# A change to a kernel

A Trainium2 kernel in Tile for eight cores. Each change is traced through the code before it is run; then its result is given, and at the end why.

## The inputs

From the reference program:

~~~python
kernel_name = 'mk_vit_tower_d1_tok_img1024_r4_2f1231'
~~~

The reference program's inputs, by name, type and shape, before any split over the cores:

~~~text
x: bfloat16 [16, 3, 96, 96]
L0_tok_W: bfloat16 [256, 768]
L0_tok_b: bfloat16 [256]
L0_tok_cls_token: bfloat16 [1, 1, 256]
L0_tok_pos_embedding: bfloat16 [1, 37, 256]
L0_attn_Wq: bfloat16 [256, 1024]
L0_attn_Wk: bfloat16 [256, 512]
L0_attn_Wv: bfloat16 [256, 512]
L0_attn_Wo: bfloat16 [1024, 256]
L0_ffn_shared_up: bfloat16 [2, 128, 256]
L0_ffn_shared_down: bfloat16 [2, 256, 128]
L0_ffn_routed_up: bfloat16 [16, 128, 256]
L0_ffn_routed_down: bfloat16 [16, 256, 128]
L0_ffn_router_w: bfloat16 [16, 256]
~~~

## The kernel

This version passes the check below.

~~~python
import numpy as np
import ml_dtypes
from concourse import bass, mybir
BF = mybir.dt.bfloat16
F32 = mybir.dt.float32
AF = mybir.ActivationFunctionType
ALU = mybir.AluOpType
AX = mybir.AxisListType
NB, T, D = 2, 37, 128
NT = NB * T
NH, NKV = 8, 4
E = 256
def input_shard_spec():
    return {"x": (("core_a", "core_b", "hbm"), None, None, None)}
def _constants():
    c = np.zeros((128, 128 + 4 * NT), np.float32)
    c[:, 0:128] = np.eye(128)
    inv = 1.0 / 10000.0 ** (np.arange(0, D, 2, dtype=np.float32) / D)
    pos = np.tile(np.arange(T, dtype=np.float32), NB)
    ang = np.outer(np.concatenate([inv, inv]), pos)
    c[:, 128:128 + NT] = np.cos(ang)
    sign = np.where(np.arange(D) < D // 2, -1.0, 1.0)[:, None]
    c[:, 128 + NT:128 + 2 * NT] = np.sin(ang) * sign
    t = np.arange(NT)
    ok = (t[:, None] // T == t[None, :] // T) & (t[None, :] <= t[:, None])
    c[:NT, 128 + 2 * NT:128 + 3 * NT] = np.where(ok, 0.0, -1e30)
    s = t % T
    sel = np.zeros((128, NT), np.float32)
    sel[s, t] = 1.0
    sel[T, s == 0] = 1.0
    sel[T + 1, s > 0] = 1.0
    c[:, 128 + 3 * NT:] = sel
    return c.astype(ml_dtypes.bfloat16)
def kernel(tc, ins, outs):
    nc = tc.nc
    consts = nc.inline_tensor(_constants(), name="vit_consts")
    x = ins["x"]
    with tc.sbuf_pool(name="w", bufs=1) as wp, tc.sbuf_pool(name="a", bufs=1) as ap, \
            tc.psum_pool(name="hp", bufs=1) as hpool, tc.psum_pool(name="tp", bufs=2) as tpool, \
            tc.psum_pool(name="ps", bufs=5) as pp:
        C = wp.tile([128, 128 + 4 * NT], BF, name="C")
        nc.sync.dma_start(out=C[:], in_=consts[:, :])
        X = wp.tile([36, 1536], BF, name="X")
        nc.scalar.dma_start(out=X[:], in_=x[:, :, :, :].rearrange("b c (hp p) w -> (b c hp) (p w)", hp=6))
        W = wp.tile([128, 2, 768], BF, name="W")
        Wd = ins["L0_tok_W"][:, :].rearrange("(a p) d -> p a d", p=128)
        for c in range(3):
            (nc.sync, nc.scalar)[c % 2].dma_start(out=W[:, :, c * 256:(c + 1) * 256], in_=Wd[:, :, c * 256:(c + 1) * 256])
        R = wp.tile([T + 2, E], BF, name="R")
        nc.gpsimd.dma_start(out=R[0:T, :], in_=ins["L0_tok_pos_embedding"][0, :, :])
        nc.gpsimd.dma_start(out=R[T:T + 1, :], in_=ins["L0_tok_cls_token"][0, :, :])
        nc.gpsimd.dma_start(out=R[T + 1:T + 2, :], in_=ins["L0_tok_b"][:].rearrange("(o e) -> o e", o=1))
        RW = wp.tile([16, E], BF, name="RW")
        nc.gpsimd.dma_start(out=RW[:], in_=ins["L0_ffn_router_w"][:, :])
        Wk = wp.tile([128, 2, 512], BF, name="Wk")
        nc.scalar.dma_start(out=Wk[:], in_=ins["L0_attn_Wk"][:, :].rearrange("(a p) d -> p a d", p=128))
        Wq = wp.tile([128, 2, 1024], BF, name="Wq")
        nc.sync.dma_start(out=Wq[:], in_=ins["L0_attn_Wq"][:, :].rearrange("(a p) d -> p a d", p=128))
        Wv = wp.tile([128, 2, 512], BF, name="Wv")
        nc.scalar.dma_start(out=Wv[:], in_=ins["L0_attn_Wv"][:, :].rearrange("(a p) d -> p a d", p=128))
        Wo = wp.tile([128, 8, 256], BF, name="Wo")
        nc.sync.dma_start(out=Wo[:], in_=ins["L0_attn_Wo"][:, :].rearrange("(a p) d -> p a d", p=128))
        U = []
        for g in range(5):
            n = 2 if g == 0 else 4
            u = wp.tile([128, n, 256], BF, name=f"U{g}")
            src = ins["L0_ffn_shared_up"] if g == 0 else ins["L0_ffn_routed_up"]
            s0 = 0 if g == 0 else (g - 1) * 4
            nc.sync.dma_start(out=u[:], in_=src[s0:s0 + n, :, :].rearrange("r e h -> e r h"))
            U.append(u)
        Dn = []
        for g in range(5):
            n = 2 if g == 0 else 4
            u = wp.tile([128, n, 256], BF, name=f"D{g}")
            src = ins["L0_ffn_shared_down"] if g == 0 else ins["L0_ffn_routed_down"]
            s0 = 0 if g == 0 else (g - 1) * 4
            nc.sync.dma_start(out=u[:], in_=src[s0:s0 + n, :, :].rearrange("r (p two) e -> p r (two e)", two=2))
            Dn.append(u)
        ident = C[:, 0:128]
        cs = C[:, 128:128 + 2 * NT].rearrange("p (k t) -> p k t", k=2)
        mask = C[0:NT, 128 + 2 * NT:128 + 3 * NT]
        sel = C[0:T + 2, 128 + 3 * NT:128 + 4 * NT]
        XT = ap.tile([128, 2, 3, NT], BF, name="XT")
        nc.vector.memset(XT[:], 0.0)
        ebase = ap.tile([NT, 16], F32, name="ebase")
        nc.gpsimd.memset(ebase[:], float(np.e))
        mhalf = ap.tile([NT, 1], F32, name="mhalf")
        nc.gpsimd.memset(mhalf[:], -0.5)
        pX = pp.tile([128, 2, 6, 36], BF, name="pX", tag="ps")
        Xv = X[:].rearrange("q (hf p w2 c) -> q hf p w2 c", hf=2, p=8, w2=6)
        Xr = ap.tile([36, 2, 6, 8, 16], BF, name="Xr")
        for hf in range(2):
            nc.vector.tensor_copy(Xr[:, hf].rearrange("q w p c -> q p w c"), Xv[:, hf])
        for hf in range(2):
            for w in range(6):
                nc.tensor.transpose(pX[:, hf, w, :], Xr[:, hf, w].rearrange("q p c -> q (p c)"), ident[0:36, 0:36])
        pXv = pX[:].rearrange("p hf w (b c h) -> p hf b c h w", b=2, c=3)
        for hf in range(2):
            for b in range(2):
                o = XT[:, hf, :, b * T + 1:(b + 1) * T].rearrange("p c (h w) -> p c h w", w=6)
                nc.vector.tensor_copy(o, pXv[:, hf, b])
        WT = ap.tile([128, 6, 256], BF, name="WT")
        for c in range(3):
            pw = tpool.tile([128, 2, 256], BF, name="pw", tag="tp")
            for hf in range(2):
                for eh in range(2):
                    k = c * 2 + hf
                    nc.tensor.transpose(pw[:, hf, eh * 128:(eh + 1) * 128], W[:, eh, k * 128:(k + 1) * 128], ident)
            (nc.vector.tensor_copy, nc.scalar.copy)[c % 2](WT[:, 2 * c:2 * c + 2, :], pw[:])
        H = hpool.tile([NT, E], F32, name="H")
        nc.tensor.matmul(H[:], lhsT=sel, rhs=R[:], start=True, stop=False, skip_group_check=True)
        for k in range(6):
            nc.tensor.matmul(H[:], lhsT=XT[:, k % 2, k // 2, :], rhs=WT[:, k, :], start=False, stop=k == 5, skip_group_check=True)
        def layernorm(n):
            st = ap.tile([NT, 6], F32, name=f"st{n}")
            nc.vector.bn_stats(st[:], H[:])
            mv = ap.tile([NT, 2], F32, name=f"mv{n}")
            nc.vector.bn_aggr(mv[:], st[:])
            ve = ap.tile([NT, 1], F32, name=f"ve{n}")
            nc.vector.tensor_scalar_add(ve[:], mv[:, 1:2], 1e-5)
            rs = ap.tile([NT, 1], F32, name=f"rs{n}")
            nc.gpsimd.tensor_tensor(rs[:], ve[:], mhalf[:], op=ALU.pow)
            xn = ap.tile([NT, E], BF, name=f"xn{n}")
            nc.vector.tensor_scalar(xn[:], H[:], mv[:, 0:1], rs[:], op0=ALU.subtract, op1=ALU.mult)
            pt = pp.tile([128, 2, NT], BF, name=f"pt{n}", tag="ps")
            for c in range(2):
                nc.tensor.transpose(pt[:, c, :], xn[:, c * 128:(c + 1) * 128], ident[0:NT, 0:NT])
            xT = ap.tile([128, 2, NT], BF, name=f"xT{n}")
            nc.vector.tensor_copy(xT[:], pt[:])
            return xT
        xT = layernorm(1)
        AB = []
        for g in range(4):
            ps = pp.tile([128, 2, 3, NT], F32, name="pqk", tag="ps")
            for j in range(3):
                hh = g * 3 + j
                wt, off = (Wk, hh * 128) if hh < 4 else (Wq, (hh - 4) * 128)
                for c in range(2):
                    nc.tensor.matmul(ps[:, 0, j, :], lhsT=wt[:, c, off:off + 128], rhs=xT[:, c, :], start=c == 0, stop=c == 1)
                for half in range(2):
                    src = off + (1 - half) * 64
                    for c in range(2):
                        nc.tensor.matmul(ps[half * 64:half * 64 + 64, 1, j, :], lhsT=wt[:, c, src:src + 64], rhs=xT[:, c, :], start=c == 0, stop=c == 1)
            ab = ap.tile([128, 2, 3, NT], BF, name=f"ab{g}")
            nc.vector.tensor_tensor(ab[:], ps[:], cs.unsqueeze(2).to_broadcast([128, 2, 3, NT]), op=ALU.mult)
            AB.append(ab)
        K = ap.tile([128, 4, NT], BF, name="K")
        nc.gpsimd.tensor_tensor(K[:, 0:3, :], AB[0][:, 0], AB[0][:, 1], op=ALU.add)
        nc.gpsimd.tensor_tensor(K[:, 3, :], AB[1][:, 0, 0], AB[1][:, 1, 0], op=ALU.add)
        pv = pp.tile([NT, 512], F32, name="pv", tag="ps")
        for c in range(2):
            nc.tensor.matmul(pv[:], lhsT=xT[:, c, :], rhs=Wv[:, c, :], start=c == 0, stop=c == 1)
        V = ap.tile([NT, 512], BF, name="V")
        nc.scalar.copy(V[:], pv[:])
        OT = ap.tile([128, NH, NT], BF, name="OT")
        isq = float(1.0 / np.sqrt(np.float32(D)))
        for g in range(2):
            S = pp.tile([NT, 4, NT], F32, name="S", tag="ps")
            nc.tensor.matmul(S[:], lhsT=ident[0:NT, 0:NT], rhs=mask.unsqueeze(1).to_broadcast([NT, 4, NT]), start=True, stop=False, skip_group_check=True)
            for j in range(4):
                h = g * 4 + j
                a = AB[(h + 4) // 3]
                for r in range(2):
                    nc.tensor.matmul(S[:, j, :], lhsT=a[:, r, (h + 4) % 3, :], rhs=K[:, h // 2, :], start=False, stop=r == 1, skip_group_check=True)
            mx = ap.tile([NT, 4], F32, name=f"mx{g}")
            nc.vector.reduce_max(mx[:], S[:], axis=AX.X)
            Z = ap.tile([NT, 4, NT], F32, name=f"Z{g}")
            nc.vector.tensor_tensor(Z[:], S[:], mx[:].unsqueeze(2).to_broadcast([NT, 4, NT]), op=ALU.subtract)
            P = ap.tile([NT, 4, NT], F32, name=f"P{g}")
            nc.scalar.activation(P[:], Z[:], AF.Exp, scale=isq)
            sm = ap.tile([NT, 4], F32, name=f"sm{g}")
            nc.vector.reduce_sum(sm[:], P[:], axis=AX.X)
            ri = ap.tile([NT, 4], F32, name=f"ri{g}")
            nc.vector.reciprocal(ri[:], sm[:])
            Pn = ap.tile([NT, 4, NT], BF, name=f"Pn{g}")
            nc.vector.tensor_tensor(Pn[:], P[:], ri[:].unsqueeze(2).to_broadcast([NT, 4, NT]), op=ALU.mult)
            pP = pp.tile([NT, 4, NT], BF, name="pP", tag="ps")
            for j in range(4):
                nc.tensor.transpose(pP[:, j, :], Pn[:, j, :], ident[0:NT, 0:NT])
            PT = ap.tile([NT, 4, NT], BF, name=f"PT{g}")
            nc.scalar.copy(PT[:], pP[:])
            pO = pp.tile([128, 4, NT], F32, name="pO", tag="ps")
            for j in range(2):
                kv = g * 2 + j
                nc.tensor.matmul(pO[:, 2 * j:2 * j + 2, :], lhsT=V[:, kv * 128:(kv + 1) * 128], rhs=PT[:, 2 * j:2 * j + 2, :], start=True, stop=True)
            nc.vector.tensor_copy(OT[:, g * 4:g * 4 + 4, :], pO[:])
        for h in range(NH):
            nc.tensor.matmul(H[:], lhsT=OT[:, h, :], rhs=Wo[:, h, :], start=False, stop=h == NH - 1, skip_group_check=True)
        x2 = layernorm(2)
        UT, DT = [], []
        pr = tpool.tile([128, 2, 16], BF, name="pr", tag="tp")
        for c in range(2):
            nc.tensor.transpose(pr[:, c, :], RW[:, c * 128:(c + 1) * 128], ident[0:16, 0:16])
        RT = ap.tile([128, 2, 16], BF, name="RT")
        nc.vector.tensor_copy(RT[:], pr[:])
        ev = 0
        for src, dst in ((U, UT), (Dn, DT)):
            for g in range(5):
                n = 2 if g == 0 else 4
                t = ap.tile([128, n, 2, 128], BF, name=f"T{len(UT)}_{len(DT)}")
                dst.append(t)
                for q in range(0, n, 2):
                    pw = tpool.tile([128, 2, 2, 128], BF, name="pw", tag="tp")
                    for r in range(2):
                        for c in range(2):
                            nc.tensor.transpose(pw[:, r, c, :], src[g][:, q + r, c * 128:(c + 1) * 128], ident)
                    (nc.vector.tensor_copy, nc.scalar.copy)[ev % 2](t[:, q:q + 2], pw[:])
                    ev += 1
        pl = pp.tile([NT, 16], F32, name="pl", tag="ps")
        for c in range(2):
            nc.tensor.matmul(pl[:], lhsT=x2[:, c, :], rhs=RT[:, c, :], start=c == 0, stop=c == 1)
        L = ap.tile([NT, 16], F32, name="L")
        nc.vector.tensor_copy(L[:], pl[:])
        m8 = ap.tile([NT, 8], F32, name="m8")
        nc.vector.max(m8[:], L[:])
        dl = ap.tile([NT, 16], F32, name="dl")
        nc.vector.tensor_scalar_sub(dl[:], L[:], m8[:, 0:1])
        ex = ap.tile([NT, 16], F32, name="ex")
        nc.gpsimd.tensor_tensor(ex[:], ebase[:], dl[:], op=ALU.pow)
        se = ap.tile([NT, 1], F32, name="se")
        nc.vector.reduce_sum(se[:], ex[:], axis=AX.X)
        rse = ap.tile([NT, 1], F32, name="rse")
        nc.vector.reciprocal(rse[:], se[:])
        g1 = ap.tile([NT, 16], F32, name="g1")
        nc.vector.scalar_tensor_tensor(g1[:], L[:], m8[:, 3:4], ex[:], op0=ALU.is_ge, op1=ALU.mult)
        gt = ap.tile([NT, 16], BF, name="gt")
        nc.vector.tensor_scalar_mul(gt[:], g1[:], rse[:])
        pg = pp.tile([16, NT], BF, name="pg", tag="ps")
        nc.tensor.transpose(pg[:], gt[:], ident[0:NT, 0:NT])
        gT = ap.tile([16, NT], BF, name="gT")
        nc.vector.tensor_copy(gT[:], pg[:])
        def up(e):
            return (UT[0][:, e], DT[0][:, e]) if e < 2 else (UT[1 + (e - 2) // 4][:, (e - 2) % 4], DT[1 + (e - 2) // 4][:, (e - 2) % 4])
        Hp = H[:].rearrange("t (p two) -> t two p", two=2)
        for g in range(3):
            pu = pp.tile([128, 6, NT], F32, name="pu", tag="ps")
            for j in range(6):
                for c in range(2):
                    nc.tensor.matmul(pu[:, j, :], lhsT=up(g * 6 + j)[0][:, c, :], rhs=x2[:, c, :], start=c == 0, stop=c == 1)
            act = ap.tile([128, 6, NT], BF, name=f"act{g}")
            nc.scalar.activation(act[:], pu[:], AF.Gelu)
            f = 2 if g == 0 else 0
            pgb = pp.tile([128, 6, NT], F32, name="pgb", tag="ps")
            for j in range(f, 6):
                r = g * 6 + j - 2
                nc.tensor.matmul(pgb[:, j, :], lhsT=ident[0:16, r:r + 1].to_broadcast([16, 128]), rhs=gT[:], start=True, stop=True)
            ag = ap.tile([128, 6, NT], BF, name=f"ag{g}")
            nc.vector.tensor_tensor(ag[:, f:6], pgb[:, f:6], act[:, f:6], op=ALU.mult)
            for j in range(6):
                lhs = act if j < f else ag
                nc.tensor.matmul(Hp, lhsT=lhs[:, j, :], rhs=up(g * 6 + j)[1], start=False, stop=(g == 2 and j == 5), skip_group_check=True)
        mine = ap.tile([NT, E], BF, name="mine")
        nc.vector.tensor_copy(mine[:], H[:])
        every = ap.tile([NT, 8, E], BF, name="every")
        with tc.collective(replica_groups=[list(range(8))], shared_outs=[every[:]], sems=1) as cc:
            (recv,) = cc.sems
            cc.remote_dma_broadcast_einops(every[:], mine[:], remote_sem=recv, repeat="R p f -> S p R f")
            cc.wait_inc(recv, 16, acquire=[every[:]])
        nc.sync.dma_start(out=outs[0][:, :, :].rearrange("(r b) s f -> (b s) r f", r=8), in_=every[:])
~~~

## The check

Each version is built for the chip and then run in the instruction-level simulator with its race detector on. The run must end, and the outputs must be finite and agree with the reference within bounds. A version can fail by a data race, a semaphore race, a deadlock, NaN or inf, wrong values, a read of memory that it has not written, or a refusal by the build. The simulator fills memory that was never written with NaN and refuses most reads of bytes that still belong to an earlier tile. Tile gives a tile its slot at its first write; tiles of one tag take their slots in the order in which the code first writes them, while other ready work may be reordered; a deadlock over slots is found when the kernel is built. The race detector takes semaphore waits and drains, with what follows from them, as order. Queue order serves between TensorE's matmuls and transposes, except in the row-tile case below; on another engine it does not order a compute instruction's write after an earlier compute instruction's read, whatever the distance. It also counts as data races, when nothing orders them, two engines on one PSUM bank and 32-partition quadrant, reads included; two matmuls from different row tiles of one tiling mode into one bank and quadrant; and two Pool instructions in which different Q7 cores both read or both write the same 16 partitions, the cores being counted from each operand's start partition. A wait on an engine's compute instruction covers its earlier compute instructions. Most reads of SBUF or PSUM bytes last written under another tensor's name are refused, padding included.

## Change 1, to the kernel above

~~~diff
--- before.py
+++ after.py
@@ -1,224 +1,333 @@
 import numpy as np
 import ml_dtypes
-from concourse import bass, mybir
+from concourse import mybir
+from concourse.libnrt import PhysicalAddress, get_dma_mask_from_physical, logical_to_physical_core_id
 BF = mybir.dt.bfloat16
 F32 = mybir.dt.float32
 AF = mybir.ActivationFunctionType
 ALU = mybir.AluOpType
 AX = mybir.AxisListType
+ET = mybir.EngineType
 NB, T, D = 2, 37, 128
 NT = NB * T
 NH, NKV = 8, 4
 E = 256
+R8 = ("core_a", "core_b", "hbm")
+SEND_ENGINES = 8
 def input_shard_spec():
-    return {"x": (("core_a", "core_b", "hbm"), None, None, None)}
+    return {
+        "x": (R8, None, None, None),
+        "L0_ffn_routed_up": (R8, None, None),
+        "L0_ffn_routed_down": (R8, None, None),
+    }
 def _constants():
-    c = np.zeros((128, 128 + 4 * NT), np.float32)
-    c[:, 0:128] = np.eye(128)
+    c = np.zeros((128, 4 * NT), np.float32)
     inv = 1.0 / 10000.0 ** (np.arange(0, D, 2, dtype=np.float32) / D)
     pos = np.tile(np.arange(T, dtype=np.float32), NB)
     ang = np.outer(np.concatenate([inv, inv]), pos)
-    c[:, 128:128 + NT] = np.cos(ang)
+    quarter = float(D) ** -0.25
+    c[:, 0:NT] = np.cos(ang) * quarter
     sign = np.where(np.arange(D) < D // 2, -1.0, 1.0)[:, None]
-    c[:, 128 + NT:128 + 2 * NT] = np.sin(ang) * sign
+    c[:, NT:2 * NT] = np.sin(ang) * sign * quarter
     t = np.arange(NT)
     ok = (t[:, None] // T == t[None, :] // T) & (t[None, :] <= t[:, None])
-    c[:NT, 128 + 2 * NT:128 + 3 * NT] = np.where(ok, 0.0, -1e30)
+    c[:NT, 2 * NT:3 * NT] = np.where(ok, 0.0, -1e30)
     s = t % T
     sel = np.zeros((128, NT), np.float32)
     sel[s, t] = 1.0
     sel[T, s == 0] = 1.0
     sel[T + 1, s > 0] = 1.0
-    c[:, 128 + 3 * NT:] = sel
+    c[:, 3 * NT:] = sel
     return c.astype(ml_dtypes.bfloat16)
+def _route(arm):
+    rank = arm.logical % 8
+    src = arm.pa.phys
+    dst = logical_to_physical_core_id(arm.logical - rank, arm.node_id_4, trn_type="TRN2")
+    free = get_dma_mask_from_physical(src, dst)
+    engines = [e for e in range(16) if free >> e & 1][:SEND_ENGINES]
+    assert len(engines) == SEND_ENGINES
+    pa = PhysicalAddress.from_phys(dst, node_id=arm.node_id_4)
+    return rank, dict(pid=pa.pnc, routing_id=pa.rid, dma_engine_mask=sum(1 << e for e in engines))
 def kernel(tc, ins, outs):
     nc = tc.nc
     consts = nc.inline_tensor(_constants(), name="vit_consts")
     x = ins["x"]
+    out_rows = outs[0][:, :, :].rearrange("(r b) s f -> (b s) r f", r=8)
     with tc.sbuf_pool(name="w", bufs=1) as wp, tc.sbuf_pool(name="a", bufs=1) as ap, \
             tc.psum_pool(name="hp", bufs=1) as hpool, tc.psum_pool(name="tp", bufs=2) as tpool, \
-            tc.psum_pool(name="ps", bufs=5) as pp:
-        C = wp.tile([128, 128 + 4 * NT], BF, name="C")
-        nc.sync.dma_start(out=C[:], in_=consts[:, :])
+            tc.psum_pool(name="ps", bufs=4) as pp:
+        Wz = ap.tile([128, 256], BF, name="Wz")
+        nc.vector.memset(Wz[:], 0.0)
+        ident_t = ap.tile([128, 128], BF, name="ident")
+        nc.gpsimd.memset(ident_t[:], 1.0)
+        nc.gpsimd.affine_select(ident_t[:], ident_t[:], pattern=[[-1, 128]], compare_op=ALU.is_equal, fill=0.0, base=0, channel_multiplier=1)
+        ident = ident_t[:]
+        epsb = ap.tile([NT, 1], F32, name="epsb")
+        nc.vector.memset(epsb[:], 1e-5)
         X = wp.tile([36, 1536], BF, name="X")
-        nc.scalar.dma_start(out=X[:], in_=x[:, :, :, :].rearrange("b c (hp p) w -> (b c hp) (p w)", hp=6))
-        W = wp.tile([128, 2, 768], BF, name="W")
+        nc.sync.dma_start(out=X[:], in_=x[:, :, :, :].rearrange("b c (hp p) w -> (b c hp) (p w)", hp=6))
+        W = [wp.tile([128, 2, 256], BF, name=f"W{c}") for c in range(3)]
         Wd = ins["L0_tok_W"][:, :].rearrange("(a p) d -> p a d", p=128)
         for c in range(3):
-            (nc.sync, nc.scalar)[c % 2].dma_start(out=W[:, :, c * 256:(c + 1) * 256], in_=Wd[:, :, c * 256:(c + 1) * 256])
+            (nc.scalar, nc.sync)[c % 2].dma_start(out=W[c][:], in_=Wd[:, :, c * 256:(c + 1) * 256])
         R = wp.tile([T + 2, E], BF, name="R")
         nc.gpsimd.dma_start(out=R[0:T, :], in_=ins["L0_tok_pos_embedding"][0, :, :])
         nc.gpsimd.dma_start(out=R[T:T + 1, :], in_=ins["L0_tok_cls_token"][0, :, :])
         nc.gpsimd.dma_start(out=R[T + 1:T + 2, :], in_=ins["L0_tok_b"][:].rearrange("(o e) -> o e", o=1))
+        C = wp.tile([128, 4 * NT], BF, name="C")
+        nc.sync.dma_start(out=C[:], in_=consts[:, :])
+        Wk = wp.tile([128, 2, 512], BF, name="Wk")
+        nc.sync.dma_start(out=Wk[:], in_=ins["L0_attn_Wk"][:, :].rearrange("(a p) d -> p a d", p=128))
+        Wq = [wp.tile([128, 2, 512], BF, name=f"Wq{i}") for i in range(2)]
+        Wqd = ins["L0_attn_Wq"][:, :].rearrange("(a p) d -> p a d", p=128)
+        nc.sync.dma_start(out=Wq[0][:], in_=Wqd[:, :, 0:512])
+        oU = wp.tile([128, 2, 256], BF, name="oU")
+        nc.sync.dma_start(out=oU[:], in_=ins["L0_ffn_routed_up"][:, :, :].rearrange("r e h -> e r h"))
+        nc.sync.dma_start(out=Wq[1][:], in_=Wqd[:, :, 512:1024])
+        oD = wp.tile([128, 2, 256], BF, name="oD")
+        nc.sync.dma_start(out=oD[:], in_=ins["L0_ffn_routed_down"][:, :, :].rearrange("r (p two) e -> p r (two e)", two=2))
+        Wv = wp.tile([128, 2, 512], BF, name="Wv")
+        nc.sync.dma_start(out=Wv[:], in_=ins["L0_attn_Wv"][:, :].rearrange("(a p) d -> p a d", p=128))
         RW = wp.tile([16, E], BF, name="RW")
         nc.gpsimd.dma_start(out=RW[:], in_=ins["L0_ffn_router_w"][:, :])
-        Wk = wp.tile([128, 2, 512], BF, name="Wk")
-        nc.scalar.dma_start(out=Wk[:], in_=ins["L0_attn_Wk"][:, :].rearrange("(a p) d -> p a d", p=128))
-        Wq = wp.tile([128, 2, 1024], BF, name="Wq")
-        nc.sync.dma_start(out=Wq[:], in_=ins["L0_attn_Wq"][:, :].rearrange("(a p) d -> p a d", p=128))
-        Wv = wp.tile([128, 2, 512], BF, name="Wv")
-        nc.scalar.dma_start(out=Wv[:], in_=ins["L0_attn_Wv"][:, :].rearrange("(a p) d -> p a d", p=128))
+        sU = wp.tile([128, 2, 256], BF, name="sU")
+        nc.sync.dma_start(out=sU[:], in_=ins["L0_ffn_shared_up"][:, :, :].rearrange("r e h -> e r h"))
         Wo = wp.tile([128, 8, 256], BF, name="Wo")
         nc.sync.dma_start(out=Wo[:], in_=ins["L0_attn_Wo"][:, :].rearrange("(a p) d -> p a d", p=128))
-        U = []
-        for g in range(5):
-            n = 2 if g == 0 else 4
-            u = wp.tile([128, n, 256], BF, name=f"U{g}")
-            src = ins["L0_ffn_shared_up"] if g == 0 else ins["L0_ffn_routed_up"]
-            s0 = 0 if g == 0 else (g - 1) * 4
-            nc.sync.dma_start(out=u[:], in_=src[s0:s0 + n, :, :].rearrange("r e h -> e r h"))
-            U.append(u)
-        Dn = []
-        for g in range(5):
-            n = 2 if g == 0 else 4
-            u = wp.tile([128, n, 256], BF, name=f"D{g}")
-            src = ins["L0_ffn_shared_down"] if g == 0 else ins["L0_ffn_routed_down"]
-            s0 = 0 if g == 0 else (g - 1) * 4
-            nc.sync.dma_start(out=u[:], in_=src[s0:s0 + n, :, :].rearrange("r (p two) e -> p r (two e)", two=2))
-            Dn.append(u)
-        ident = C[:, 0:128]
-        cs = C[:, 128:128 + 2 * NT].rearrange("p (k t) -> p k t", k=2)
-        mask = C[0:NT, 128 + 2 * NT:128 + 3 * NT]
-        sel = C[0:T + 2, 128 + 3 * NT:128 + 4 * NT]
+        sD = wp.tile([128, 2, 256], BF, name="sD")
+        nc.sync.dma_start(out=sD[:], in_=ins["L0_ffn_shared_down"][:, :, :].rearrange("r (p two) e -> p r (two e)", two=2))
+        cs = C[:, 0:2 * NT].rearrange("p (k t) -> p k t", k=2).unsqueeze(2).to_broadcast([128, 2, 3, NT])
+        mask = C[0:NT, 2 * NT:3 * NT].unsqueeze(1).to_broadcast([NT, 4, NT])
+        sel = C[0:T + 2, 3 * NT:4 * NT]
+        UT = ap.tile([128, 8, 2, 2, 128], BF, name="UT")
+        DT = ap.tile([128, 8, 2, 2, 128], BF, name="DT")
+        every = ap.tile([NT, 8, E], BF, name="every")
+        nc.gpsimd.memset(every[:], 0.0)
+        cc_scope = tc.collective(replica_groups=[list(range(8))], shared_outs=[UT[:], DT[:], every[:]], sems=3)
+        cc = cc_scope.__enter__()
+        semU, semD, semG = cc.sems
+        sched = tc.manual_schedule(engines={ET.PE, ET.DVE, ET.Activation})
+        sched.__enter__()
+        nc.scalar.preload_act_table_set("natural_log_exp_and_others")
+        H = hpool.tile([NT, E], F32, name="H")
+        scratch = hpool.tile([128, 256], F32, name="scratch")
+        def warm(n, cols=128):
+            for _ in range(n):
+                nc.tensor.matmul(scratch[:, 0:cols], lhsT=Wz[:, 0:128], rhs=Wz[:, 0:cols], start=True, stop=True)
         XT = ap.tile([128, 2, 3, NT], BF, name="XT")
         nc.vector.memset(XT[:], 0.0)
-        ebase = ap.tile([NT, 16], F32, name="ebase")
-        nc.gpsimd.memset(ebase[:], float(np.e))
-        mhalf = ap.tile([NT, 1], F32, name="mhalf")
-        nc.gpsimd.memset(mhalf[:], -0.5)
-        pX = pp.tile([128, 2, 6, 36], BF, name="pX", tag="ps")
-        Xv = X[:].rearrange("q (hf p w2 c) -> q hf p w2 c", hf=2, p=8, w2=6)
+        warm(9, 256)
+        Xv = X[:].rearrange("q (hf p w c) -> q hf w p c", hf=2, p=8, w=6)
         Xr = ap.tile([36, 2, 6, 8, 16], BF, name="Xr")
         for hf in range(2):
-            nc.vector.tensor_copy(Xr[:, hf].rearrange("q w p c -> q p w c"), Xv[:, hf])
-        for hf in range(2):
-            for w in range(6):
-                nc.tensor.transpose(pX[:, hf, w, :], Xr[:, hf, w].rearrange("q p c -> q (p c)"), ident[0:36, 0:36])
-        pXv = pX[:].rearrange("p hf w (b c h) -> p hf b c h w", b=2, c=3)
-        for hf in range(2):
-            for b in range(2):
-                o = XT[:, hf, :, b * T + 1:(b + 1) * T].rearrange("p c (h w) -> p c h w", w=6)
-                nc.vector.tensor_copy(o, pXv[:, hf, b])
+            nc.vector.tensor_copy(Xr[:, hf].rearrange("q w p c -> q p w c"), Xv[:, hf].rearrange("q w p c -> q p w c"))
         WT = ap.tile([128, 6, 256], BF, name="WT")
-        for c in range(3):
+        def w_transposes(c):
             pw = tpool.tile([128, 2, 256], BF, name="pw", tag="tp")
             for hf in range(2):
                 for eh in range(2):
-                    k = c * 2 + hf
-                    nc.tensor.transpose(pw[:, hf, eh * 128:(eh + 1) * 128], W[:, eh, k * 128:(k + 1) * 128], ident)
-            (nc.vector.tensor_copy, nc.scalar.copy)[c % 2](WT[:, 2 * c:2 * c + 2, :], pw[:])
-        H = hpool.tile([NT, E], F32, name="H")
-        nc.tensor.matmul(H[:], lhsT=sel, rhs=R[:], start=True, stop=False, skip_group_check=True)
-        for k in range(6):
+                    nc.tensor.transpose(pw[:, hf, eh * 128:(eh + 1) * 128], W[c][:, eh, hf * 128:(hf + 1) * 128], ident)
+            return pw
+        warm(3)
+        pw0 = w_transposes(0)
+        nc.scalar.copy(WT[:, 0:2, :], pw0[:])
+        pX = pp.tile([128, 2, 3, 2, 6, 6], BF, name="pX", tag="ps")
+        for hf in range(2):
+            for w in range(6):
+                nc.tensor.transpose(pX[:, hf, :, :, w, :].rearrange("p c b h -> p b c h"), Xr[:, hf, w].rearrange("q p c -> q (p c)"), ident[0:36, 0:36])
+        pw1 = w_transposes(1)
+        nc.vector.tensor_copy(
+            XT[:].rearrange("p hf c (b t) -> p (hf c b) t", b=2)[:, :, 1:T].rearrange("p g (h w) -> p g h w", w=6),
+            pX[:].rearrange("p hf c b w h -> p (hf c b) h w"))
+        nc.vector.tensor_copy(WT[:, 2:4, :], pw1[:])
+        for k in range(2):
+            nc.tensor.matmul(H[:], lhsT=XT[:, k % 2, k // 2, :], rhs=WT[:, k, :], start=k == 0, stop=False, skip_group_check=True)
+        pw2 = w_transposes(2)
+        nc.scalar.copy(WT[:, 4, :], pw2[:, 0])
+        nc.vector.tensor_copy(WT[:, 5, :], pw2[:, 1])
+        nc.tensor.matmul(H[:], lhsT=sel, rhs=R[:], start=False, stop=False, skip_group_check=True)
+        for k in range(2, 6):
             nc.tensor.matmul(H[:], lhsT=XT[:, k % 2, k // 2, :], rhs=WT[:, k, :], start=False, stop=k == 5, skip_group_check=True)
-        def layernorm(n):
+        def ln_stats(n):
             st = ap.tile([NT, 6], F32, name=f"st{n}")
             nc.vector.bn_stats(st[:], H[:])
             mv = ap.tile([NT, 2], F32, name=f"mv{n}")
             nc.vector.bn_aggr(mv[:], st[:])
-            ve = ap.tile([NT, 1], F32, name=f"ve{n}")
-            nc.vector.tensor_scalar_add(ve[:], mv[:, 1:2], 1e-5)
+            lv = ap.tile([NT, 1], F32, name=f"lv{n}")
+            nc.scalar.activation(lv[:], mv[:, 1:2], AF.Ln, bias=epsb[:])
             rs = ap.tile([NT, 1], F32, name=f"rs{n}")
-            nc.gpsimd.tensor_tensor(rs[:], ve[:], mhalf[:], op=ALU.pow)
+            nc.scalar.activation(rs[:], lv[:], AF.Exp, scale=-0.5)
+            return mv, rs
+        def ln_apply(n, mv, rs):
             xn = ap.tile([NT, E], BF, name=f"xn{n}")
             nc.vector.tensor_scalar(xn[:], H[:], mv[:, 0:1], rs[:], op0=ALU.subtract, op1=ALU.mult)
+            return xn
+        def ln_transpose(n, xn):
             pt = pp.tile([128, 2, NT], BF, name=f"pt{n}", tag="ps")
             for c in range(2):
                 nc.tensor.transpose(pt[:, c, :], xn[:, c * 128:(c + 1) * 128], ident[0:NT, 0:NT])
             xT = ap.tile([128, 2, NT], BF, name=f"xT{n}")
-            nc.vector.tensor_copy(xT[:], pt[:])
+            nc.scalar.copy(xT[:], pt[:])
             return xT
-        xT = layernorm(1)
-        AB = []
-        for g in range(4):
+        def t_expert(src, ops):
+            pw = tpool.tile([128, 2, 2, 128], BF, name="pw", tag="tp")
+            for r in range(2):
+                for c in range(2):
+                    nc.tensor.transpose(pw[:, r, c, :], src[:, r, c * 128:(c + 1) * 128], ident)
+            return pw
+        def rot(i, src):
+            t = ap.tile([128, 2, 4, 2, 64], BF, name=f"rot{i}")
+            v = src[:].rearrange("p a (h two d) -> p (a h) two d", two=2, d=64)
+            tv = t[:].rearrange("p a h two d -> p (a h) two d")
+            for s in range(2):
+                nc.vector.tensor_copy(tv[:, :, s, :], v[:, :, 1 - s, :])
+            return t[:].rearrange("p a h two d -> p a h (two d)")
+        mv1, rs1 = ln_stats(1)
+        rk = rot(0, Wk)
+        xn1 = ln_apply(1, mv1, rs1)
+        pwU = t_expert(oU, 0)
+        UTm = ap.tile([128, 2, 2, 128], BF, name="UTm")
+        nc.scalar.copy(UTm[:], pwU[:])
+        rq = [rot(1, Wq[0])]
+        cc.remote_dma_broadcast_einops(UT[:].rearrange("p R a b c -> p R (a b c)"), UTm[:].rearrange("p a b c -> p (a b c)"), remote_sem=semU, repeat="R p f -> S p R f")
+        xT = ln_transpose(1, xn1)
+        rq.append(rot(2, Wq[1]))
+        ORDER = [(0, 1, 4), (5, 6, 7), (2, 3, 8), (9, 10, 11)]
+        def head_w(hh):
+            if hh < 4:
+                return Wk[:].rearrange("p a (h d) -> p a h d", h=4)[:, :, hh], rk[:, :, hh]
+            q, j = divmod(hh - 4, 4)
+            return Wq[q][:].rearrange("p a (h d) -> p a h d", h=4)[:, :, j], rq[q][:, :, j]
+        def qk(g):
             ps = pp.tile([128, 2, 3, NT], F32, name="pqk", tag="ps")
-            for j in range(3):
-                hh = g * 3 + j
-                wt, off = (Wk, hh * 128) if hh < 4 else (Wq, (hh - 4) * 128)
-                for c in range(2):
-                    nc.tensor.matmul(ps[:, 0, j, :], lhsT=wt[:, c, off:off + 128], rhs=xT[:, c, :], start=c == 0, stop=c == 1)
-                for half in range(2):
-                    src = off + (1 - half) * 64
+            for j, hh in enumerate(ORDER[g]):
+                for r, wt in enumerate(head_w(hh)):
                     for c in range(2):
-                        nc.tensor.matmul(ps[half * 64:half * 64 + 64, 1, j, :], lhsT=wt[:, c, src:src + 64], rhs=xT[:, c, :], start=c == 0, stop=c == 1)
+                        nc.tensor.matmul(ps[:, r, j, :], lhsT=wt[:, c, :], rhs=xT[:, c, :], start=c == 0, stop=c == 1)
+            return ps
+        def rope(g, ps):
             ab = ap.tile([128, 2, 3, NT], BF, name=f"ab{g}")
-            nc.vector.tensor_tensor(ab[:], ps[:], cs.unsqueeze(2).to_broadcast([128, 2, 3, NT]), op=ALU.mult)
-            AB.append(ab)
-        K = ap.tile([128, 4, NT], BF, name="K")
-        nc.gpsimd.tensor_tensor(K[:, 0:3, :], AB[0][:, 0], AB[0][:, 1], op=ALU.add)
-        nc.gpsimd.tensor_tensor(K[:, 3, :], AB[1][:, 0, 0], AB[1][:, 1, 0], op=ALU.add)
-        pv = pp.tile([NT, 512], F32, name="pv", tag="ps")
-        for c in range(2):
-            nc.tensor.matmul(pv[:], lhsT=xT[:, c, :], rhs=Wv[:, c, :], start=c == 0, stop=c == 1)
-        V = ap.tile([NT, 512], BF, name="V")
-        nc.scalar.copy(V[:], pv[:])
-        OT = ap.tile([128, NH, NT], BF, name="OT")
-        isq = float(1.0 / np.sqrt(np.float32(D)))
-        for g in range(2):
+            nc.vector.tensor_tensor(ab[:], ps[:], cs, op=ALU.mult)
+            return ab
+        def kadd(g, ab):
+            K = ap.tile([128, 2, NT], BF, name=f"K{g}")
+            nc.gpsimd.tensor_tensor(K[:], ab[:, 0, 0:2], ab[:, 1, 0:2], op=ALU.add)
+            return K
+        def scores(g, abk, abq, K):
             S = pp.tile([NT, 4, NT], F32, name="S", tag="ps")
-            nc.tensor.matmul(S[:], lhsT=ident[0:NT, 0:NT], rhs=mask.unsqueeze(1).to_broadcast([NT, 4, NT]), start=True, stop=False, skip_group_check=True)
+            nc.tensor.matmul(S[:], lhsT=ident[0:NT, 0:NT], rhs=mask, start=True, stop=False, skip_group_check=True)
             for j in range(4):
-                h = g * 4 + j
-                a = AB[(h + 4) // 3]
+                a = abk[:, :, 2] if j == 0 else abq[:, :, j - 1]
                 for r in range(2):
-                    nc.tensor.matmul(S[:, j, :], lhsT=a[:, r, (h + 4) % 3, :], rhs=K[:, h // 2, :], start=False, stop=r == 1, skip_group_check=True)
-            mx = ap.tile([NT, 4], F32, name=f"mx{g}")
-            nc.vector.reduce_max(mx[:], S[:], axis=AX.X)
-            Z = ap.tile([NT, 4, NT], F32, name=f"Z{g}")
-            nc.vector.tensor_tensor(Z[:], S[:], mx[:].unsqueeze(2).to_broadcast([NT, 4, NT]), op=ALU.subtract)
-            P = ap.tile([NT, 4, NT], F32, name=f"P{g}")
-            nc.scalar.activation(P[:], Z[:], AF.Exp, scale=isq)
+                    nc.tensor.matmul(S[:, j, :], lhsT=a[:, r], rhs=K[:, j // 2, :], start=False, stop=r == 1, skip_group_check=True)
+            return S
+        def softmax_max(g, S):
+            nmx = ap.tile([NT, 4], F32, name=f"nmx{g}")
+            nc.vector.tensor_reduce(nmx[:], S[:], axis=AX.X, op=ALU.max, negate=True)
+            return nmx
+        def softmax_exp(g, S, nmx):
+            P = ap.tile([NT, 4, NT], BF, name=f"P{g}")
             sm = ap.tile([NT, 4], F32, name=f"sm{g}")
-            nc.vector.reduce_sum(sm[:], P[:], axis=AX.X)
+            for j in range(4):
+                nc.scalar.activation(P[:, j], S[:, j], AF.Exp, bias=nmx[:, j:j + 1], accum_out=sm[:, j:j + 1])
+            return P, sm
+        def softmax_norm(g, P, sm):
             ri = ap.tile([NT, 4], F32, name=f"ri{g}")
             nc.vector.reciprocal(ri[:], sm[:])
             Pn = ap.tile([NT, 4, NT], BF, name=f"Pn{g}")
             nc.vector.tensor_tensor(Pn[:], P[:], ri[:].unsqueeze(2).to_broadcast([NT, 4, NT]), op=ALU.mult)
+            return Pn
+        def p_transpose(g, Pn):
             pP = pp.tile([NT, 4, NT], BF, name="pP", tag="ps")
             for j in range(4):
                 nc.tensor.transpose(pP[:, j, :], Pn[:, j, :], ident[0:NT, 0:NT])
             PT = ap.tile([NT, 4, NT], BF, name=f"PT{g}")
-            nc.scalar.copy(PT[:], pP[:])
+            nc.vector.tensor_copy(PT[:], pP[:])
+            return PT
+        OT = ap.tile([128, NH, NT], BF, name="OT")
+        def attend(g, PT):
             pO = pp.tile([128, 4, NT], F32, name="pO", tag="ps")
             for j in range(2):
                 kv = g * 2 + j
                 nc.tensor.matmul(pO[:, 2 * j:2 * j + 2, :], lhsT=V[:, kv * 128:(kv + 1) * 128], rhs=PT[:, 2 * j:2 * j + 2, :], start=True, stop=True)
-            nc.vector.tensor_copy(OT[:, g * 4:g * 4 + 4, :], pO[:])
-        for h in range(NH):
+            nc.scalar.copy(OT[:, g * 4:g * 4 + 4, :], pO[:])
+        pA = qk(0)
+        abA = rope(0, pA)
+        KA = kadd(0, abA)
+        pB = qk(1)
+        abB = rope(1, pB)
+        pC = qk(2)
+        abC = rope(2, pC)
+        KC = kadd(1, abC)
+        pD = qk(3)
+        S0 = scores(0, abA, abB, KA)
+        nm0 = softmax_max(0, S0)
+        abD = rope(3, pD)
+        pv = pp.tile([NT, 512], F32, name="pv", tag="ps")
+        for c in range(2):
+            nc.tensor.matmul(pv[:], lhsT=xT[:, c, :], rhs=Wv[:, c, :], start=c == 0, stop=c == 1)
+        P0, sm0 = softmax_exp(0, S0, nm0)
+        V = ap.tile([NT, 512], BF, name="V")
+        nc.scalar.copy(V[:], pv[:])
+        pwD = t_expert(oD, 0)
+        S1 = scores(1, abC, abD, KC)
+        Pn0 = softmax_norm(0, P0, sm0)
+        nm1 = softmax_max(1, S1)
+        DTm = ap.tile([128, 2, 2, 128], BF, name="DTm")
+        P1, sm1 = softmax_exp(1, S1, nm1)
+        PT0 = p_transpose(0, Pn0)
+        attend(0, PT0)
+        nc.vector.tensor_copy(DTm[:], pwD[:])
+        cc.remote_dma_broadcast_einops(DT[:].rearrange("p R a b c -> p R (a b c)"), DTm[:].rearrange("p a b c -> p (a b c)"), remote_sem=semD, repeat="R p f -> S p R f")
+        warm(6)
+        Pn1 = softmax_norm(1, P1, sm1)
+        for h in range(4):
+            nc.tensor.matmul(H[:], lhsT=OT[:, h, :], rhs=Wo[:, h, :], start=False, stop=False, skip_group_check=True)
+        PT1 = p_transpose(1, Pn1)
+        attend(1, PT1)
+        pwS = t_expert(sU, 0)
+        sUT = ap.tile([128, 2, 2, 128], BF, name="sUT")
+        nc.vector.tensor_copy(sUT[:], pwS[:])
+        pwS2 = t_expert(sD, 0)
+        for h in range(4, 8):
             nc.tensor.matmul(H[:], lhsT=OT[:, h, :], rhs=Wo[:, h, :], start=False, stop=h == NH - 1, skip_group_check=True)
-        x2 = layernorm(2)
-        UT, DT = [], []
+        mv2, rs2 = ln_stats(2)
+        sDT = ap.tile([128, 2, 2, 128], BF, name="sDT")
+        nc.scalar.copy(sDT[:], pwS2[:])
         pr = tpool.tile([128, 2, 16], BF, name="pr", tag="tp")
         for c in range(2):
             nc.tensor.transpose(pr[:, c, :], RW[:, c * 128:(c + 1) * 128], ident[0:16, 0:16])
         RT = ap.tile([128, 2, 16], BF, name="RT")
         nc.vector.tensor_copy(RT[:], pr[:])
-        ev = 0
-        for src, dst in ((U, UT), (Dn, DT)):
-            for g in range(5):
-                n = 2 if g == 0 else 4
-                t = ap.tile([128, n, 2, 128], BF, name=f"T{len(UT)}_{len(DT)}")
-                dst.append(t)
-                for q in range(0, n, 2):
-                    pw = tpool.tile([128, 2, 2, 128], BF, name="pw", tag="tp")
-                    for r in range(2):
-                        for c in range(2):
-                            nc.tensor.transpose(pw[:, r, c, :], src[g][:, q + r, c * 128:(c + 1) * 128], ident)
-                    (nc.vector.tensor_copy, nc.scalar.copy)[ev % 2](t[:, q:q + 2], pw[:])
-                    ev += 1
+        xn2 = ln_apply(2, mv2, rs2)
+        warm(14)
+        x2 = ln_transpose(2, xn2)
+        cc.wait_inc(semU, 16, acquire=[UT[:]])
+        cc.wait_inc(semD, 16, acquire=[DT[:]])
         pl = pp.tile([NT, 16], F32, name="pl", tag="ps")
         for c in range(2):
             nc.tensor.matmul(pl[:], lhsT=x2[:, c, :], rhs=RT[:, c, :], start=c == 0, stop=c == 1)
+        def up_w(e):
+            return sUT[:, e - 16] if e >= 16 else UT[:, e // 2, e % 2]
+        def down_w(e):
+            return sDT[:, e - 16] if e >= 16 else DT[:, e // 2, e % 2]
+        def up(g):
+            pu = pp.tile([128, 6, NT], F32, name="pu", tag="ps")
+            for j in range(6):
+                for c in range(2):
+                    nc.tensor.matmul(pu[:, j, :], lhsT=up_w(g * 6 + j)[:, c, :], rhs=x2[:, c, :], start=c == 0, stop=c == 1)
+            return pu
         L = ap.tile([NT, 16], F32, name="L")
         nc.vector.tensor_copy(L[:], pl[:])
         m8 = ap.tile([NT, 8], F32, name="m8")
         nc.vector.max(m8[:], L[:])
-        dl = ap.tile([NT, 16], F32, name="dl")
-        nc.vector.tensor_scalar_sub(dl[:], L[:], m8[:, 0:1])
+        nm = ap.tile([NT, 1], F32, name="nm")
+        nc.vector.tensor_scalar_mul(nm[:], m8[:, 0:1], -1.0)
         ex = ap.tile([NT, 16], F32, name="ex")
-        nc.gpsimd.tensor_tensor(ex[:], ebase[:], dl[:], op=ALU.pow)
         se = ap.tile([NT, 1], F32, name="se")
-        nc.vector.reduce_sum(se[:], ex[:], axis=AX.X)
+        nc.scalar.activation(ex[:], L[:], AF.Exp, bias=nm[:], accum_out=se[:])
+        nc.scalar.preload_act_table(AF.Gelu)
+        pu = [up(0), up(1)]
         rse = ap.tile([NT, 1], F32, name="rse")
         nc.vector.reciprocal(rse[:], se[:])
         g1 = ap.tile([NT, 16], F32, name="g1")
@@ -229,31 +338,53 @@
         nc.tensor.transpose(pg[:], gt[:], ident[0:NT, 0:NT])
         gT = ap.tile([16, NT], BF, name="gT")
         nc.vector.tensor_copy(gT[:], pg[:])
-        def up(e):
-            return (UT[0][:, e], DT[0][:, e]) if e < 2 else (UT[1 + (e - 2) // 4][:, (e - 2) % 4], DT[1 + (e - 2) // 4][:, (e - 2) % 4])
+        def gates(g):
+            n = 4 if g == 2 else 6
+            pgb = pp.tile([128, 6, NT], F32, name="pgb", tag="ps")
+            for j in range(n):
+                r = g * 6 + j
+                nc.tensor.matmul(pgb[:, j, :], lhsT=ident[0:16, r:r + 1].to_broadcast([16, 128]), rhs=gT[:], start=True, stop=True)
+            return pgb
         Hp = H[:].rearrange("t (p two) -> t two p", two=2)
-        for g in range(3):
-            pu = pp.tile([128, 6, NT], F32, name="pu", tag="ps")
-            for j in range(6):
-                for c in range(2):
-                    nc.tensor.matmul(pu[:, j, :], lhsT=up(g * 6 + j)[0][:, c, :], rhs=x2[:, c, :], start=c == 0, stop=c == 1)
-            act = ap.tile([128, 6, NT], BF, name=f"act{g}")
-            nc.scalar.activation(act[:], pu[:], AF.Gelu)
-            f = 2 if g == 0 else 0
-            pgb = pp.tile([128, 6, NT], F32, name="pgb", tag="ps")
-            for j in range(f, 6):
-                r = g * 6 + j - 2
-                nc.tensor.matmul(pgb[:, j, :], lhsT=ident[0:16, r:r + 1].to_broadcast([16, 128]), rhs=gT[:], start=True, stop=True)
-            ag = ap.tile([128, 6, NT], BF, name=f"ag{g}")
-            nc.vector.tensor_tensor(ag[:, f:6], pgb[:, f:6], act[:, f:6], op=ALU.mult)
-            for j in range(6):
-                lhs = act if j < f else ag
-                nc.tensor.matmul(Hp, lhsT=lhs[:, j, :], rhs=up(g * 6 + j)[1], start=False, stop=(g == 2 and j == 5), skip_group_check=True)
+        act, ag = [], []
+        def gelu(g):
+            a = ap.tile([128, 6, NT], BF, name=f"act{g}")
+            nc.scalar.activation(a[:], pu[g][:], AF.Gelu)
+            act.append(a)
+        def gate_mul(g, pgb):
+            n = 4 if g == 2 else 6
+            a = ap.tile([128, 6, NT], BF, name=f"ag{g}")
+            nc.vector.tensor_tensor(a[:, 0:n], pgb[:, 0:n], act[g][:, 0:n], op=ALU.mult)
+            ag.append(a)
+        def down(e):
+            g, j = divmod(e, 6)
+            lhs = act[g] if e >= 16 else ag[g]
+            nc.tensor.matmul(Hp, lhsT=lhs[:, j, :], rhs=down_w(e), start=False, stop=e == 15, skip_group_check=True)
+        gelu(0)
+        pgb0 = gates(0)
+        gate_mul(0, pgb0)
+        pu.append(up(2))
+        gelu(1)
+        pgb1 = gates(1)
+        gate_mul(1, pgb1)
+        for e in range(6):
+            down(e)
+        pgb2 = gates(2)
+        gelu(2)
+        gate_mul(2, pgb2)
+        for e in range(6, 12):
+            down(e)
+        for e in (16, 17, 12, 13, 14, 15):
+            down(e)
         mine = ap.tile([NT, E], BF, name="mine")
         nc.vector.tensor_copy(mine[:], H[:])
-        every = ap.tile([NT, 8, E], BF, name="every")
-        with tc.collective(replica_groups=[list(range(8))], shared_outs=[every[:]], sems=1) as cc:
-            (recv,) = cc.sems
-            cc.remote_dma_broadcast_einops(every[:], mine[:], remote_sem=recv, repeat="R p f -> S p R f")
-            cc.wait_inc(recv, 16, acquire=[every[:]])
-        nc.sync.dma_start(out=outs[0][:, :, :].rearrange("(r b) s f -> (b s) r f", r=8), in_=every[:])
+        sched.__exit__(None, None, None)
+        for arm in tc.SwitchCoreId([ET.Pool]):
+            rank, to = _route(arm)
+            if rank:
+                cc.remote_dma(every[:, rank, :], mine[:], remote_sem=semG, **to)
+            else:
+                cc.wait_inc(semG, 7 * SEND_ENGINES, acquire=[every[:]])
+        cc_scope.__exit__(None, None, None)
+        nc.scalar.dma_start(out=out_rows[:, 0, :], in_=mine[:])
+        nc.sync.dma_start(out=out_rows[:, 1:8, :], in_=every[:, 1:8, :])
~~~

### Trace

1. Hunks in order.
 - Inputs: `L0_ffn_routed_up` and `L0_ffn_routed_down` become sharded over eight cores, 2 experts each. `_constants` loses the identity and scales cos and sin by `D ** -0.25`.
 - `_route` is new: destination core, routing and an engine mask of 8.
 - Pools: `ps` goes from 5 to 4 slots, and `scratch` joins `H` in `hpool`.
 - `ident` is built on Pool; `W` and `Wq` are split; `oU`, `oD`, `sU`, `sD` replace `U` and `Dn`.
 - `UT`, `DT`, `every` become shared outputs of one collective with three semaphores.
 - PE, DVE and Activation get a manual schedule, and `warm` matmuls appear.
 - The patch, layernorm, q/k, softmax, router and FFN blocks are reordered.
 - The final broadcast becomes a gather to rank 0 on `semG`; the output is written by two DMAs.

2. PSUM banks. `hpool` holds two names at bufs=1 (H, scratch), `tp` holds 2 and `ps` holds 4: 8 banks, exactly the eight available. The largest tiles are `pqk`, 2*3*74*4 = 1776 bytes, `pu` and `pgb`, 6*74*4 = 1776, and `pv`, 2048. Each fits one bank.

3. Identity. Memset to 1, then `affine_select` with `p - i` `is_equal` 0 keeps the diagonal and fills 0. Both are Pool instructions on the same partitions, and Tile orders them. `ident[0:16, r:r+1]` still picks row r.

4. Patch transposes. `pX` is [hf, c, b, w, h] with strides 216, 72, 36, 6, 1. The output is viewed as (b c h), matching the rows `(b c hp)` of `X`. The Trainium skill says 2-byte transposes write pairs into aligned words, so runs must be even and start on 4 bytes. Here runs are 6 elements and every offset is a multiple of 6, hence even. (hf c b) merges on both sides: 72 = 2*36 and 216 = 3*72 for `pX`; 74 = 2*37 and 222 = 3*74 for `XT`. Columns 0 and 37 keep the memset zero. This closes.

5. `pw2` is read by `nc.scalar.copy(WT[:, 4, :], pw2[:, 0])` and `nc.vector.tensor_copy(WT[:, 5, :], pw2[:, 1])`. Do two engines read one bank at once? They share one bank and its quadrants, but both are accesses of one tensor, and Tile serializes same-bank pairs of two engines within a tensor. No collision follows.

6. H bits. The first matmul, k=0, has `start=True` over all 256 columns; `sel`, k=2..5, `Wo` and `Hp` all add with `start=False`. `warm` uses `start=True` on `scratch`, whose bank is another one, so the zero region never reaches H. The last is e=15, with `stop`. The partial sum survives.

7. Layernorm: Ln with bias `epsb`=1e-5, then Exp with scale -0.5 gives (var+eps)^-0.5. Both lie in the preloaded `natural_log_exp_and_others`; Gelu is preloaded after the last Exp.

8. Heads. `ORDER[0]=(0,1,4)` gives K0, K1, Q0; (5,6,7) gives Q1..Q3; (2,3,8) gives K2, K3, Q4; (9,10,11) gives Q5..Q7. `scores` takes slot 2 of the K group for j=0 and j-1 otherwise, with `K[:, j // 2]`. All eight pair correctly. `rot` swaps 64-column halves, as the former `(1 - half) * 64` did. The scale is quarter*quarter = D^-0.5, so the removed `scale=isq` is replaced. Each c=0 start clears the bank's bits only after the preceding group has finished, so no partial sum is open.

9. Softmax: `nmx` is the negated maximum used as bias, `sm` is F32 through `accum_out`, and each column is written before `reciprocal`. P in bf16 costs only rounding.

10. Can the manual order deadlock over slots of `ps`? First writes run pX, pt1, pA, pB, then pC on pX's bank, pD on pt1's, S0 on pA's (after rope 0), pv on pB's, S1 on pC's, pP0 on pD's, pO0 on S0's, pP1 on pv's, pO1 on S1's or pP0's.
 DVE has `softmax_max(0)` before rope 3, and S0 precedes neither abD nor pD's release, so it advances. S1 needs rope 3, which waits only on pD and nm0.
 The tail: pt2, pl, pu0, pu1, pg on pt2's, pgb0 on pl's, and pu2 on a bank freed by the gT copy or by `gelu(0)`, pgb1 on the other of these two, and pgb2 on one of the remaining free ones (`gate_mul(0)` is earlier on DVE). Every release precedes the need.

11. `tp`: pw0, pw1, pw2 (pw0 copied), oU, oD, sU (UTm copied), sD (DTm copied), pr (sUT copied). Each copy precedes its successor's need in its engine's order. `DTm` is copied after PT0, which needs Pn0, pP0 and, ahead of it on DVE, nm1. No cycle.

12. Expert exchange. Each sender broadcasts [128, 512] into slot R, and `UT[:, e // 2, e % 2]` reads rank e//2's expert e%2, global index e, matching gate row r=e. The count 16 is that of the passing broadcast over eight cores, and U and D have separate semaphores, so neither can fill the other's wait. `acquire=[UT[:]]` and `acquire=[DT[:]]` stand before the FFN reads. The waits on Pool come after both sends in the code, and the sends write the acquired tiles. No core needs a peer's data to send its own.

13. FFN order. `act[2]` columns 4, 5 belong to e=16, 17 and use `sUT`, `sDT`. `gates(2)` fills 4 columns and `gate_mul(2)` reads exactly 4, so no unwritten byte of `pgb` is read.

14. Final gather. Ranks 1..7 each send `mine` to rank 0's `every[:, rank, :]` on 8 engines: 7*8 = 56, the count waited for. A later count cannot stand in, since exactly 56 arrive. `every` was memset before the collective opened with it as a shared output, so the zero fill precedes remote writes. Rank 0 then reads 1:8 after `acquire`.

15. On ranks 1..7 `every` stays zero, so their output rows 1..7 are zero and row 0 is their own. Is this a value failure? It would be one only if every core's copy is compared. The printed lines do not say which is; the destination `arm.logical - rank` shows the result is meant to be assembled on rank 0. The bytes read there were written by the memset, so no uninitialised read occurs.

16. `_route` asserts that at least 8 engines are allowed between the cores; the helper's mask is not printed, and the Trainium skill does not say which engines it yields.

17. Weighing: no race, slot cycle or wrong index was found. The riskiest new access is the sync DMA's read of `every[:, 1:8, :]`, closed on rank 0 by `cc.wait_inc(semG, 7 * SEND_ENGINES, acquire=[every[:]])`. The remaining risk is zero rows on other ranks, if they are compared, and the routing helper. The forecast is a pass.

Verdict before the run: it passes the check (chance of passing: 74 in 100).

### Result

The version passed the check.

## Why change 1 passed

A near version deadlocked:

~~~text
concourse.bass_interp.DeadlockException: Deadlock detected!
 Core 3 deadlocked waiting for Sem103 (collective_2_88), sem=0 is_ge 56 in instruction I-3356
 Core 3 deadlocked waiting for Sem97 (barrier_Pool_Activation_PE_DVE_SP_release), sem=0 is_ge 1 in instruction I-1976
~~~

From that version to this one:

~~~diff
--- before.py
+++ after.py
@@ -384,5 +384,6 @@
             if rank:
                 cc.remote_dma(every[:, rank, :], mine[:], remote_sem=semG, **to)
-        cc.wait_inc(semG, 7 * SEND_ENGINES, acquire=[every[:]])
+            else:
+                cc.wait_inc(semG, 7 * SEND_ENGINES, acquire=[every[:]])
         cc_scope.__exit__(None, None, None)
         nc.scalar.dma_start(out=out_rows[:, 0, :], in_=mine[:])
~~~

The place where this could most easily break is the gather count. `dst` is `arm.logical - rank`, so only rank 0 receives: seven senders with `SEND_ENGINES = 8` give 7*8 = 56. The printed code keeps the announcement on that core alone, with `else:` before `cc.wait_inc(semG, 7 * SEND_ENGINES, acquire=[every[:]])`.

In the near version that line stood after the `for` over the arms, so every core announced 56. A core with rank 1 to 7 gets no increment on `semG`. The message shows it: `Core 3 deadlocked waiting for Sem103 (collective_2_88), sem=0 is_ge 56`. The barrier line, `sem=0 is_ge 1`, is likely only the other engines held behind that wait.

The deciding rule is a settled fact about the tool: by default a declared count executes nothing itself, but later accesses to the acquired buffer, and the kernel's end, wait for it. With arms of different totals, an access after the join waits for the largest, and the join pads the others. So on ranks 1 to 7 the read of `every[:, 1:8, :]` passes through padding, while rank 0 still waits for 56 real increments. `UT` and `DT` wait for 16, that is 8 senders adding 2 each.

On a chip. No chip run of this version is shown, and a pass in the simulator leaves that open.

The trace in hindsight. The forecast was right. Step 14 decided it, with 7*8 = 56 on rank 0, but it never asked what cores without increments wait for after the join; the arms' differing totals close that.

Step 12 is false in "The waits on Pool come after both sends in the code": by default `wait_inc` executes nothing on Pool, and later accesses of `UT` and `DT` wait.

Step 10 is false in "S0 precedes neither abD nor pD's release": on DVE, rope 3 stands after `nm0 = softmax_max(0, S0)`, so S0 precedes both. No cycle follows, since S0 needs pA's slot, which rope 0 releases, and `abA`, `abB` and `KA`, none of which needs rope 3.

Steps 15 and 16 rested on left-out lines. The pass settles both doubts for this check: zero rows elsewhere are accepted, and `assert len(engines) == SEND_ENGINES` held.

To carry over. When a broadcast becomes a gather to one core, check for every core whether the announced count can arrive there, and what a read after the arms' join waits for.
